# A change to a kernel

A Trainium2 kernel in raw Bass. Each change is traced through the code before it is run; then its result is given, and at the end why.

## The inputs

The reference program's inputs, by name, type and shape:

~~~text
x: float32 [8, 256, 256]
cond_1024: float32 [8, 256]
mask_Bx1x1xS_ff0: float32 [8, 1, 1, 256]
L0_cond_c_attn_w: float32 [256, 768]
L0_cond_c_attn_b: float32 [768]
L0_cond_c_proj_w: float32 [256, 256]
L0_cond_c_proj_b: float32 [256]
L0_cond_uk_w: float32 [256, 256]
L0_cond_uk_b: float32 [256]
L0_cond_uv_w: float32 [256, 256]
L0_cond_uv_b: float32 [256]
L1_cond_W: float32 [256, 512]
L1_cond_b: float32 [256]
L1_cond_alpha: float32 [256]
~~~

## The kernel

This version passes the check below. Parts that the changes do not touch are left out, as marked.

~~~python
import concourse.bass as bass
from concourse import mybir
from contextlib import ExitStack
# ... lines 4 to 9 stand in the diff
P = 128
HIDDEN_SCORE = -30000.0
PAIRS = [(0, 0), (0, 1), (1, 0), (1, 1), (0, 2), (2, 0)]
def build(nc, x, cond, mask, attn_w, attn_b, proj_w, proj_b, uk_w, uk_b, uv_w, uv_b, rec_w, rec_b, alpha, out):
    B, S, E = x.shape
    H, D = 16, 16
    EC = E // P
    TB = S // P
    G = H // 4
    HALF = B // 2
    NQ = HALF * P
    SLOTS = len(PAIRS) * D
    MASK0, SHIFT0, ROWS = SLOTS, SLOTS + 3, SLOTS + 6
    STEP = EC * B
    GS = 16
    NG = S // GS
    QUARTERS = TB * 2
    BATCHES = TB * B
    UNITS = BATCHES * G
    UNITS_0 = B * G
    EARLY = 2
    FIRST = (B + EARLY) * G
    ATT_STEPS = 4 * (UNITS - FIRST)
    VD = D + 1
    ctx = ExitStack()
    with ctx:
        def sb(name, shape, dt=F32):
            return ctx.enter_context(nc.sbuf_tensor(name, shape, dt))
# ... lines 38 to 43 left out
        def view(first, count, pattern=None, **sizes):
            v = region[:, first * NQ:(first + count) * NQ]
            return v.rearrange(pattern, **sizes) if pattern else v
# ... lines 47 to 50 left out
        w_uv = view(7, 1, "p (c e) -> p c e", c=EC)
        ukT = view(8, 1, "p (c e) -> p c e", c=EC)
        uvT = view(9, 2, "p (c n) -> p c n", c=EC)
        parts = view(11, 3).bitcast(BF16).rearrange("p (a i n) -> p a i n", a=2, i=3)
        prob = view(0, 4, "p (a c n) -> p a c n", a=2, c=2)
# ... lines 56 to 79 stand in the diff
        parts_img = sb("parts_img", [P, 3, EC, B], BF16)
        img_full = sb("img_full", [P, EC, B])
        img_rest = sb("img_rest", [P, EC, B])
        mask_parts = sb("mask_parts", [B, 3, S], BF16)
# ... lines 84 to 90 left out
        V = Vflat[:, 0:TB * B * H * VD].rearrange("p (t b h d) -> p t b h d", t=TB, b=B, h=H)
        row_max = sb("row_max", [P, 2, H * HALF])
        shift = sb("shift", [H * HALF, P])
        shift_rest = sb("shift_rest", [H * HALF, P])
# ... lines 95 to 103 stand in the diff
        ones_rows = Hf[0:3, 0:GS].rearrange("p t c -> p (t c)").bitcast(BF16)
        H1 = sb("H1", [P, 2, STEP], F16)
        H2 = sb("H2", [P, 2, STEP], F16)
        gate = sb("gate", [P, 2, STEP, 2])
        arg = sb("arg", [P, 2, STEP, 2])
        def psum(name, shape):
            return ctx.enter_context(nc.psum_tensor(name, shape, F32))
        pG = psum("pG", [P, 2, 512])
# ... lines 112 to 115 left out
        pX = psum("pX", [P, 512])
        scr = {"k": dram("scr_k", [3, E, TB, B * P], BF16), "q": dram("scr_q", [3, E, TB, B * P], BF16)}
        scr_img = dram("scr_img", [3, E, B], BF16)
        scr_mask = dram("scr_mask", [3, TB, B * P], BF16)
        names = """in_x0a in_x0b in_x1 in_cond in_uk in_attn in_small in_uv in_rec in_mask in_proj consts
            tile_full act_tiles dve_tiles kq_hi kq_mid kq_rest kq_low kq_stored0 kq_stored1
            img_hi img_rest_s img_mid img_low img_stored img_stacked vimg_ready
# ... lines 123 to 133 stand in the diff
        def kq_tiles(kind, tb):
            return [(kind, (tb, m, hf), "act") for hf in range(2) for m in range(EC)]
        def v_tiles(tb):
            return [("v", (tb, b), "dve") for b in range(0, B, 2)]
# ... lines 138 to 144 stand in the diff
            return [pS[:, 0, :], pS[:, 1, :], pP[:], pI[:]][n % BANKS]
        def tiles_done(engine, n):
            return sum(t[2] == engine for t in TILES[:n + 1])
# ... lines 148 to 150 left out
        def tile_at(kind, where=None):
            return next(n for n, t in enumerate(TILES) if t[0] == kind and (where is None or t[1] == where))
        SPLITS = [t for t in TILES if t[0] in "kq"]
# ... lines 154 to 186 left out
        SEED_FROM = 8
        YT_FIRST = S // 2 + 24
        @block.sync
        def _(sp):
            def rows_of(b0, b1, tb):
                return x[b0:b1, tb * P:(tb + 1) * P, :].rearrange("b p e -> p b e")
            sp.dma_start(xin[:, 0, 0:HALF], rows_of(0, HALF, 0)).then_inc(s["in_x0a"], 16)
# ... lines 194 to 205 stand in the diff
            sp.dma_start(b_uv[:].rearrange("a (h c) -> a h c", c=32)[:, :, 0:D],
                         uv_b.rearrange("(a h d) -> a h d", a=1, d=D)).then_inc(s["in_small"], 16)
            sp.dma_start(w_uv, uv_w.rearrange("(c p) e -> p c e", p=P)).then_inc(s["in_uv"], 16)
# ... lines 209 to 215 stand in the diff
            def store_split(n):
                kind, (tb, m, hf), _ = SPLITS[n]
                sp.wait_ge(s["kq_hi"], 2 * (n + 1))
                sp.wait_ge(s["kq_mid"], n + 1)
                sp.wait_ge(s["kq_low"], n + 1)
                sp.dma_start(scr[kind][:, m * P:(m + 1) * P, tb, hf * NQ:(hf + 1) * NQ].rearrange("i p n -> p i n"),
                             parts[:, n % 2]).then_inc(s[f"kq_stored{n % 2}"], 16)
            def stack(kind, tb, hf):
                w = 2 * tb + hf
                last = max(n for n, t in enumerate(SPLITS) if t[0] == kind and t[1][0] == tb and t[1][2] == hf)
                wait_stored(sp, last)
                wait_stored(sp, last - 1)
                cols = slice(hf * NQ, (hf + 1) * NQ)
                for i, (pq, pk) in enumerate(PAIRS):
                    src = scr[kind][pk if kind == "k" else pq, :, tb, cols].rearrange("(h d) n -> d h n", d=D)
                    to = slice(i * D, (i + 1) * D)
                    dst = Kst[to, tb, :, cols] if kind == "k" else Qbuf[w % 3][to]
                    sp.dma_start(dst, src).then_inc(s[f"stack_{kind}{w}"], 16)
# ... lines 234 to 242 left out
            sp.wait_ge(s["mask_p"], 4)
# ... lines 244 to 246 left out
            sp.wait_ge(s["img_low"], 1)
# ... lines 248 to 251 left out
            sp.wait_ge(s["mask_stored"], 48)
# ... lines 253 to 255 left out
            sp.wait_ge(s["img_stored"], 16 * EC)
# ... lines 257 to 262 left out
            sp.dma_start(w_rec[:], rec_w.rearrange("(c p) e -> p c e", p=P)).then_inc(s["in_rec"], 16)
            for n in range(8, 11):
                store_split(n)
            wait_tile_empty(sp, tile_at("x", (1, EC - 1, 1)))
            ones(Qbuf[2][MASK0:MASK0 + 3].rearrange("i h (c n) -> i (h c) n", n=ones_n), "ones_q2")
            store_split(11)
            stack("k", 1, 0)
            store_split(12)
            store_split(13)
            stack("k", 1, 1)
# ... lines 273 to 281 stand in the diff
                sp.dma_start(out[b:b + 2, tb * P:(tb + 1) * P, :].rearrange("b p e -> p b e"),
                             y_out[:, n % 2]).then_inc(s[f"out_sent{n % 2}"], 16)
            for half in range(2):
                sp.wait_ge(s[f"out_sent{half}"], 16 * (BATCHES // 4))
        @block.gpsimd
        def _(pool):
            n = 0
            def step(ins):
                ins.then_inc(s["consts"], 1)
                pool.wait_ge(s["consts"], n + 1)
                return 1
            n += step(pool.memset(ident[:], 0.0))
            n += step(pool.affine_select(out=ident[:], in_=ident[:], compare_op=ALU.not_equal, fill=1.0, base=0,
                                         pattern=[[-1, P]], channel_multiplier=1))
            n += step(pool.memset(b_uv[:], 1.0))
            n += step(pool.memset(uvT, 0.0))
            n += step(pool.memset(ones_rows, 1.0))
            n += step(pool.memset(w_proj[:], 0.0))
            n += step(pool.memset(Vflat[:], 1.0))
# ... lines 301 to 308 stand in the diff
                                         fill=HIDDEN_SCORE, base=0, pattern=[[-1, P]], channel_multiplier=1))
            n += step(pool.memset(causal_kq[:], 0.0))
            n += step(pool.affine_select(out=causal_kq[:], in_=causal_kq[:], compare_op=ALU.is_ge,
                                         fill=HIDDEN_SCORE, base=0, pattern=[[1, P]], channel_multiplier=-1))
            n += step(pool.memset(Kimg[SLOTS:P], 1.0))
            n += step(pool.affine_select(out=Kimg[SLOTS:P], in_=Kimg[SLOTS:P], compare_op=ALU.is_ge, fill=0.0,
                                         base=-(SHIFT0 - SLOTS), pattern=[[0, H], [0, B]], channel_multiplier=1))
# ... lines 316 to 318 left out
            for i in range(len(SPLITS)):
# ... lines 320 to 322 left out
                pool.tensor_tensor(parts[:, i % 2, 1], full[:, i % 2], parts[:, i % 2, 0], ALU.subtract
                                   ).then_inc(s["kq_mid"], 1)
            for w in range(QUARTERS):
                pool.wait_ge(s["shift_step"], 5 * (w + 1))
# ... lines 327 to 339 stand in the diff
                    pool.tensor_scalar(zq[:, g % 2, :, k * B:(k + 1) * B, 0], src, 0.5, None, ALU.mult
                                       ).then_inc(s["zq_ready"], 1)
            def add_z(g):
                tb, q0 = (g * GS) // P, (g * GS) % P
                pool.wait_ge(s["h_full"], GS * (g + 1))
                pool.wait_ge(s["zq_ready"], EC * (g + 1))
                for k in range(EC):
                    z = zT[:, k, tb, :, q0:q0 + GS].rearrange("p b q -> p q b")
                    h = Hf[:, (g % 2) * GS:(g % 2 + 1) * GS, k * B:(k + 1) * B]
                    pool.tensor_tensor(z, z, h, ALU.add).then_inc(s["y_ready"], 1)
            halve(0)
            halve(1)
            for g in range(NG):
                if g + 2 < NG:
                    pool.wait_ge(s["h_full"], GS * (g + 1))
# ... lines 355 to 357 left out
        def _(pe):
            pe.wait_ge(s["consts"], 2)
            seen = set()
            def wait_once(name, value=16):
                if (name, value) not in seen:
                    seen.add((name, value))
                    pe.wait_ge(s[name], value)
            def first_stage(n):
# ... lines 366 to 368 left out
                ps = bank(n)
                if kind == "x":
                    tb, k, hf = where
                    wait_once("in_x1" if tb else "in_x0" + "ab"[hf])
                    for i in range(HALF):
                        last = pe.transpose(ps[:, i * P:(i + 1) * P], xin[:, tb, hf * HALF + i, k * P:(k + 1) * P],
                                            ident[:])
                elif kind == "cond":
# ... lines 377 to 392 stand in the diff
                    wait_tile_empty(pe, tile_at("x", (tb, EC - 1, hf)))
                    o = (0 if kind == "q" else E) + m * P
                    for k in range(EC):
                        last = pe.matmul(ps, w_attn[:, k, o:o + P],
                                         xT[:, k, tb, hf * HALF:(hf + 1) * HALF, :].rearrange("p b q -> p (b q)"),
                                         start=(k == 0), stop=(k == EC - 1))
                elif kind == "kimg":
                    wait_tile_empty(pe, tile_at("uk"))
                    for m in range(EC):
                        for k in range(EC):
                            last = pe.matmul(ps[:, m * B:(m + 1) * B], ukT[:, k, m * P:(m + 1) * P], condT[:, k, :],
                                             start=(k == 0), stop=(k == EC - 1), skip_group_check=True)
                elif kind == "v":
                    tb, b0 = where
                    for i in range(2):
                        for k in range(EC):
                            last = pe.matmul(ps[:, i * E:(i + 1) * E], xT[:, k, tb, b0 + i, :],
                                             w_attn[:, k, 2 * E:3 * E], start=(k == 0), stop=(k == EC - 1),
                                             skip_group_check=True)
                elif kind == "vimg":
                    wait_tile_empty(pe, tile_at("uv"))
                    for g in range(G):
                        dst = ps[:, g * B:(g + 1) * B]
                        pe.matmul(dst, b_uv[:, g * P:(g + 1) * P], ones_row[:, 0:B], start=True, stop=False,
                                  skip_group_check=True)
# ... lines 418 to 420 left out
                last.then_inc(s["tile_full"], 1)
            def ring(n):
# ... lines 423 to 425 left out
                if kind == "turn":
                    pe.wait_ge(s["ring_read"], n)
                    pe.transpose(ps[0:H * HALF, 0:P], row_max[:, w % 2, :], ident[:]).then_inc(s["ring_full"], 1)
# ... lines 429 to 451 left out
            def image_scores(n):
# ... lines 453 to 461 left out
                last.then_inc(s["img_full_s"], 1)
            def scores(i):
                n, g = i // G, i % G
                qb, b = batch_of(n)
                if i >= 2:
                    pe.wait_ge(s["prob_ready"], probs_done(i - 1 if qb else i - 2))
                wait_once("shift_sent", 48 * (n // HALF + 1))
# ... lines 469 to 471 left out
                for j in range(4):
                    h = 4 * g + j
                    last = pe.matmul(pS[:, own, j * P:(j + 1) * P], Kst[0:ROWS, qb, h, b * P:(b + 1) * P],
                                     queries(n, h), start=False, stop=True, skip_group_check=True)
                    if qb:
                        last = pe.matmul(pS[:, 1, j * P:(j + 1) * P], Kst[0:ROWS, 0, h, b * P:(b + 1) * P],
                                         queries(n, h), start=True, stop=True, skip_group_check=True)
                last.then_inc(s["score_full"], 1)
            def values(i, heads=range(4)):
                n, g = i // G, i % G
                qb, b = batch_of(n)
                if heads[0] == 0:
                    if g == 0 and n:
                        pe.wait_ge(s["raw_ready"], G * n)
                    pe.wait_ge(s["prob_ready"], probs_done(i))
                for j in heads:
                    for c in range(qb + 1):
                        first = (((qb if c == 0 else 0) * B + b) * H + 4 * g + j) * VD
                        last = pe.matmul(pV[32 * j:32 * j + 32, g * P:(g + 1) * P], Vflat[:, first:first + 32],
                                         prob[:, i % 2, c, j * P:(j + 1) * P], start=(c == 0), stop=(c == qb),
# ... lines 492 to 502 stand in the diff
                if p == 0:
                    pe.wait_ge(s["att_ready"], G * HALF * (w + 1))
                if g == 0:
                    if (w, m) == (QUARTERS - 1, 1):
                        pe.wait_ge(s["img_prob"], BATCHES)
                    elif w or m:
                        pe.wait_ge(s["z_ready"], 2 * (EC * w + m))
                ins = pe.matmul(ps[:], w_proj[:, g, m * P:(m + 1) * P],
                                att[:, w % 2, g, :, :].rearrange("p b q -> p (b q)"),
                                start=(g == 0), stop=(g == G - 1))
                if g == G - 1:
                    ins.then_inc(s["proj_full"], 1)
# ... lines 515 to 524 left out
            pe.wait_ge(s["act_tiles"], tiles_done("act", len(TILES)))
# ... lines 526 to 528 left out
            for i in range(FIRST):
                n, g = i // G, i % G
                scores(i)
                for r in ring_beside_unit(i):
# ... lines 533 to 540 stand in the diff
                    for p in range(EC * G):
                        projection(n // HALF - 1, p)
            def seed(g, i):
# ... lines 544 to 564 stand in the diff
                    last = pe.matmul(pG[:, 0, m * B:(m + 1) * B], whT[:, k, m * P:(m + 1) * P],
                                     Hf[:, 2 * GS - 1, k * B:(k + 1) * B], start=False, stop=True,
                                     skip_group_check=True)
            last.then_inc(s["gate_sum"], 1)
# ... lines 569 to 579 stand in the diff
                                                 skip_group_check=True)
                last.then_inc(s["gate_sum"], 1)
            def rows_back(n, i):
                tb, b0 = n // (B // 2), 2 * (n % (B // 2))
                if i == 0:
                    pe.wait_ge(s["y_ready"], EC * (NG // TB) * (tb + 1))
                    if n >= 2:
                        pe.wait_ge(s["yt_copied"], n - 1)
                    else:
                        pe.wait_ge(s["prob_ready"], probs_done(UNITS - 1))
                ps = pS[:, n % 2, :]
                for k in range(EC):
                    last = pe.transpose(ps[:, i * E + k * P:i * E + (k + 1) * P], zT[:, k, tb, b0 + i, :], ident[:])
                if i:
                    last.then_inc(s["yt_full"], 1)
            for t in range(S):
                g, st = t // GS, t % GS
                if t:
                    step_gates(t)
                if t < ATT_STEPS + 2:
                    i, phase, n, ug = steps_of(t)
                    if phase == 0 and i < UNITS:
                        scores(i)
                    if phase == (1 if i < UNITS else 0):
                        values(i - 1, range(0, 2))
                    if phase == (2 if i < UNITS else 1):
# ... lines 606 to 618 stand in the diff
            for n in range(B // 2, BATCHES // 2):
                for i in range(2):
                    rows_back(n, i)
        @block.scalar
        def _(act):
            for n, (kind, where, who) in enumerate(TILES):
# ... lines 625 to 627 left out
                ps = bank(n)
                if kind == "x":
                    tb, k, hf = where
# ... lines 631 to 652 stand in the diff
                    i = SPLIT_OF[n]
# ... lines 654 to 660 stand in the diff
                        wait_stored(act, i - 2)
                    act.activation(full[:, i % 2], ps, ACT.Identity, bias=b_qk[:, c:c + 1], scale=scale
                                   ).then_inc(s["kq_hi"], 1)
                    act.activation(parts[:, i % 2, 0], ps, ACT.Identity, bias=b_qk[:, c:c + 1], scale=scale
                                   ).then_inc(s["kq_hi"], 1)
                    act.wait_ge(s["kq_hi"], 2 * (i + 1))
                    act.sem_inc(s["act_tiles"], 1)
                elif kind == "kimg":
# ... lines 669 to 671 left out
                    for m in range(EC):
                        act.activation(parts_img[:, 0, m, :], ps[:, m * B:(m + 1) * B], ACT.Identity,
                                       bias=b_uk[:, m:m + 1]).then_inc(s["img_hi"], 1)
                    act.wait_ge(s["img_hi"], 2 * EC)
                    act.sem_inc(s["act_tiles"], 1)
            def weights(i, banks):
                qb = i // UNITS_0
                act.wait_ge(s["score_full"], i + 1)
                if i >= 2:
                    act.wait_ge(s["pv_full"], i - 1)
                for c in banks:
                    act.activation(prob[:, i % 2, c, :], pS[:, c if qb else i % 2, :], ACT.Exp
                                   ).then_inc(s["prob_ready"], 1)
            def image_weights(n):
                act.wait_ge(s["img_full_s"], n + 1)
                if n:
                    act.wait_ge(s["raw_ready"], G * n)
                act.activation(prob_img, pI[:], ACT.Exp).then_inc(s["img_prob"], 1)
# ... lines 690 to 693 left out
            wait_stored(act, len(SPLITS) - 2)
            for i in range(FIRST):
# ... lines 696 to 708 stand in the diff
                act.activation(H1[:, t % 2], arg[:, t % 2, :, 1], ACT.Tanh).then_inc(s["h_hi"], 1)
                if st == 0:
                    if g >= 2:
                        act.wait_ge(s["y_ready"], EC * (g - 1))
                    else:
                        act.wait_ge(s["ones_q2"], 16)
                act.activation(Hf[:, t % (2 * GS), :], arg[:, t % 2, :, 1], ACT.Tanh).then_inc(s["h_full"], 1)
                if t < ATT_STEPS:
                    i, phase, n, ug = steps_of(t)
# ... lines 718 to 721 left out
                if 0 <= t - YT_FIRST < 4 * (B // 2) and (t - YT_FIRST) % 4 == 2:
# ... lines 723 to 726 left out
                    act.activation(y_out[:, rows_out % 2].rearrange("p b e -> p (b e)"), pS[:, rows_out % 2, :],
                                   ACT.Copy).then_inc(s["yt_copied"], 1)
        @block.vector
        def _(dve):
            dve.wait_ge(s["in_mask"], 16)
            dve.tensor_copy(mask_parts[:, 0, :], mask_in).then_inc(s["mask_p"], 1)
            dve.wait_ge(s["mask_p"], 1)
            dve.tensor_tensor(mask_rest, mask_in, mask_parts[:, 0, :], ALU.subtract).then_inc(s["mask_p"], 1)
            dve.wait_ge(s["mask_p"], 2)
            dve.tensor_copy(mask_parts[:, 1, :], mask_rest).then_inc(s["mask_p"], 1)
            dve.wait_ge(s["mask_p"], 3)
            dve.tensor_tensor(mask_parts[:, 2, :], mask_rest, mask_parts[:, 1, :], ALU.subtract
# ... lines 739 to 745 stand in the diff
                ps = bank(n)
                if kind in ("k", "q"):
# ... lines 748 to 766 left out
                elif kind == "v":
                    tb, b0 = where
                    dve.wait_ge(s["tile_full"], n + 1)
                    dve.wait_ge(s["consts"], CONSTS)
                    for i in range(2):
                        ins = dve.tensor_tensor(V[:, tb, b0 + i, :, 0:D],
                                                ps[:, i * E:(i + 1) * E].rearrange("p (h d) -> p h d", h=H),
                                                b_v[:].rearrange("p (h d) -> p h d", h=H), ALU.add)
                    ins.then_inc(s["dve_tiles"], 1)
                elif kind == "vimg":
                    dve.wait_ge(s["tile_full"], n + 1)
                    dve.tensor_copy(Vimg[:].rearrange("p g b -> p (g b)"), ps[:, 0:G * B]
                                    ).then_inc(s["dve_tiles"], 1)
# ... lines 780 to 793 stand in the diff
                if kind == "max":
                    _, _, b, h0, nh = RING[n]
                    cols = 1 + P * (w // 2 + 1)
                    dve.tensor_reduce(row_max[:, w % 2].rearrange("p (h b) -> p h b", b=HALF)[:, h0:h0 + nh, b % HALF],
# ... lines 798 to 815 left out
            def add_image(n, g):
                b = n % B
                if g == 0:
# ... lines 819 to 842 stand in the diff
                dve.wait_ge(s["proj_full"], EC * w + m + 1)
                ps = pI if (w, m) == (QUARTERS - 1, 1) else pP
                z = zT[:, m, qb, b0:b0 + 2, :].rearrange("p b q -> p (b q)")
                dve.scalar_tensor_tensor(z, ps[:, 2 * i * P:2 * (i + 1) * P], b_proj[:, m:m + 1], z,
                                         ALU.add, ALU.add).then_inc(s["z_ready"], 1)
# ... lines 848 to 853 stand in the diff
            wait_stored(dve, len(SPLITS) - 1)
            wait_stored(dve, len(SPLITS) - 2)
            for i in range(FIRST):
                n, g = i // G, i % G
                for r in ring_beside_unit(i):
                    ring(r)
                if g == 0 and n:
# ... lines 861 to 867 stand in the diff
                    for m in range(EC):
                        for c in range(2):
                            add_x(n // HALF - 1, m, c)
            def attention_piece(t, side):
                if t < ATT_STEPS:
                    i, phase, n, ug = steps_of(t)
# ... lines 874 to 891 stand in the diff
            for t in range(S):
                g, st = t // GS, t % GS
                prev = (t + 2 * GS - 1) % (2 * GS)
                pair = zq[:, g % 2, st]
                if t:
                    dve.wait_ge(s["h_full"], t)
                    if t >= 2:
                        dve.wait_ge(s["gate_sum"], t)
                    dve.tensor_tensor(H2[:, (t - 1) % 2], Hf[:, prev, :], H1[:, (t - 1) % 2], ALU.subtract
                                      ).then_inc(s["h_low"], 1)
                if st == 0:
                    dve.wait_ge(s["zq_ready"], EC * (g + 1))
                for k in range(EC):
                    c = slice(k * B, (k + 1) * B)
                    dve.scalar_tensor_tensor(pair[:, c, 1], Hf[:, prev, c], leak[:, k:k + 1], pair[:, c, 0],
                                             ALU.mult, ALU.add).then_inc(s["q_ready"], 1)
                attention_piece(t, 0)
                dve.wait_ge(s["gate_ready"], t + 1)
                dve.wait_ge(s["q_ready"], EC * (t + 1))
                dve.tensor_tensor_scan(arg[:, t % 2].rearrange("p a b -> p (a b)"),
                                       gate[:, t % 2].rearrange("p a b -> p (a b)"),
                                       pair.rearrange("p a b -> p (a b)"), 0.0, ALU.mult, ALU.add
                                       ).then_inc(s["arg_ready"], 1)
                attention_piece(t, 1)
            for n in range(B // 2, BATCHES // 2):
# ... lines 917 to 937 left out
~~~

## The check

Each version is built for the chip and then run in the instruction-level simulator with its race detector on. The run must end, and the outputs must be finite and agree with the reference within bounds. A version can fail by a data race, a semaphore race, a deadlock, NaN or inf, wrong values, a read of memory that it has not written, or a refusal by the build. The simulator fills memory that was never written with NaN and refuses most reads of bytes that still belong to an earlier tile. The race detector takes semaphore waits and drains, with what follows from them, as order. Queue order serves between TensorE's matmuls and transposes, except in the row-tile case below; on another engine it does not order a compute instruction's write after an earlier compute instruction's read, whatever the distance. It also counts as data races, when nothing orders them, two engines on one PSUM bank and 32-partition quadrant, reads included; two matmuls from different row tiles of one tiling mode into one bank and quadrant; and two Pool instructions in which different Q7 cores both read or both write the same 16 partitions, the cores being counted from each operand's start partition. A wait on an engine's compute instruction covers its earlier compute instructions. Most reads of SBUF or PSUM bytes last written under another tensor's name are refused, padding included.

## Change 1, to the kernel above

~~~diff
--- before.py
+++ after.py
@@ -4,6 +4,7 @@
 F32 = mybir.dt.float32
 BF16 = mybir.dt.bfloat16
 F16 = mybir.dt.float16
+I32 = mybir.dt.int32
 ALU = mybir.AluOpType
 ACT = mybir.ActivationFunctionType
 AX_X = mybir.AxisListType.X
@@ -56,24 +57,26 @@
         att = view(4, 8, "p (a g b q) -> p a g b q", a=2, g=G, b=HALF)
         att_raw = view(12, 1)
         prob_img = view(13, 1)
-        att_inv = view(14, 1)
+        inv_rows = view(14, 1)[0:4]
         y_out = view(0, 2, "p (a b e) -> p a b e", a=2, b=2)
         w_proj = sb("w_proj", [P, G, E])
         w_rec = sb("w_rec", [P, EC, 2 * E])
         cond_in = sb("cond_in", [B, E])
-        bias_rows = sb("bias_rows", [5 * EC, P])
-        bias_cols = sb("bias_cols", [P, 5 * EC])
+        bias_rows = sb("bias_rows", [6 * EC, P])
+        bias_cols = sb("bias_cols", [P, 6 * EC])
         b_qk, b_uk = bias_cols[:, 0:2 * EC], bias_cols[:, 2 * EC:3 * EC]
         b_proj, alpha_in = bias_cols[:, 3 * EC:4 * EC], bias_cols[:, 4 * EC:5 * EC]
+        b_gate = bias_cols[:, 5 * EC:6 * EC]
         b_v = sb("b_v", [P, E])
         b_uv = sb("b_uv", [1, G * P])
-        b_rec = sb("b_rec", [1, E])
         ident = sb("ident", [P, P])
         ident_b = sb("ident_b", [P, P], BF16)
         causal_qk = sb("causal_qk", [P, P], BF16)
         causal_kq = sb("causal_kq", [P, P], BF16)
         ones_row = sb("ones_row", [1, P])
-        sel_den = sb("sel_den", [P, P])
+        sel_den = sb("sel_den", [4, P])
+        den = sb("den", [P, 512 * 4 // P])
+        den_inv = sb("den_inv", [P, 512 * 4 // P])
         xT = sb("xT", [P, EC, TB, B, P])
         zT = xT
         condT = sb("condT", [P, EC, B])
@@ -95,9 +98,15 @@
         shift_parts = sb("shift_parts", [H * HALF, 3, P], BF16)
         whT = sb("whT", [P, EC, E])
         wzT = sb("wzT", [P, EC, E])
-        wh_rest = sb("wh_rest", [P, EC * E])
-        mask_in, mask_rest = wh_rest[0:B, 0:S], wh_rest[0:B, S:2 * S]
-        wh_parts = sb("wh_parts", [P, 3, EC, E], BF16)
+        mask_in = sb("mask_in", [B, S])[:]
+        mask_rest = sb("mask_rest", [B, S])[:]
+        wh_parts = sb("wh_parts", [P, 2, EC, E], F16)
+        tops = sb("tops", [P, EC])
+        row_top = sb("row_top", [P, 1])
+        row_scale = sb("row_scale", [P, 1])
+        gate_scale = sb("gate_scale", [P, 1])
+        b_gate_rows = sb("b_gate_rows", [EC, P])
+        sel_gate = sb("sel_gate", [EC, GS * STEP])
         leak = sb("leak", [P, EC])
         zq = w_rec[:].rearrange("p c e -> p (c e)").rearrange("p (a t c i) -> p a t c i", a=2, t=GS, i=2)
         Hf = sb("Hf", [P, 2 * GS, STEP])
@@ -123,11 +132,11 @@
             mask_p mask_stored mask_stacked ones_k ones_q ones_q2
             stack_k0 stack_k1 stack_k2 stack_k3 stack_q0 stack_q1 stack_q2 stack_q3
             ring_full ring_read shift_step shift_sent
-            score_full prob_ready pv_full img_full_s img_prob raw_ready den_full inv_ready att_ready proj_full z_ready
-            wh_split bias_ready b_scaled h0_ready zq_ready y_ready seeded gate_sum gate_ready h_hi h_full h_low
+            score_full prob_ready pv_full img_full_s img_prob raw_ready den_sent den_inverted inv_sent inv_full att_ready proj_full z_ready
+            wh_split bias_ready b_scaled h0_ready top_step w_scaled zq_ready y_ready seeded gate_sum gate_ready h_hi h_full h_low
             q_ready arg_ready yt_full yt_copied out_sent0 out_sent1""".split()
         s = {n: sem(n) for n in names}
-        CONSTS = 19
+        CONSTS = 21
         block = ctx.enter_context(nc.Block())
         def x_tiles(tb):
             return [("x", (tb, k, hf), "act") for hf in range(2) for k in range(EC)]
@@ -138,7 +147,7 @@
         TILES_A = (x_tiles(0) + [("cond", (), "act")] + kq_tiles("k", 0) + kq_tiles("q", 0)
                    + [("uk", (), "act"), ("kimg", (), "act"), ("uv", (), "act"), ("vimg", (), "dve")]
                    + v_tiles(0) + x_tiles(1) + kq_tiles("k", 1))
-        TILES_B = kq_tiles("q", 1) + v_tiles(1) + [("wh", (), "act"), ("wz", (), "act")]
+        TILES_B = kq_tiles("q", 1) + v_tiles(1) + [("wh", (), "act"), ("wz", (), "act"), ("bg", (), "act")]
         TILES = TILES_A + TILES_B
         BANKS = 4
         def bank(n):
@@ -194,12 +203,12 @@
             sp.dma_start(xin[:, 0, HALF:B], rows_of(HALF, B, 0)).then_inc(s["in_x0b"], 16)
             sp.dma_start(w_attn, attn_w.rearrange("(c p) e -> p c e", p=P)).then_inc(s["in_attn"], 16)
             sp.dma_start(cond_in[:], cond).then_inc(s["in_cond"], 16)
-            for row, vec in ((0, attn_b[0:2 * E]), (2 * EC, uk_b), (3 * EC, proj_b), (4 * EC, alpha)):
+            for row, vec in ((0, attn_b[0:2 * E]), (2 * EC, uk_b), (3 * EC, proj_b), (4 * EC, alpha),
+                             (5 * EC, rec_b)):
                 rows = vec.rearrange("(m p) -> m p", p=P)
                 sp.dma_start(bias_rows[row:row + rows.shape[0]], rows).then_inc(s["in_small"], 16)
             sp.dma_start(b_v[:], attn_b[2 * E:3 * E].rearrange("(a e) -> a e", a=1).to_broadcast([P, E])
                          ).then_inc(s["in_small"], 16)
-            sp.dma_start(b_rec[:], rec_b.rearrange("(a e) -> a e", a=1)).then_inc(s["in_small"], 16)
             sp.dma_start(mask_in, mask.rearrange("b i j k -> (b i j) k")).then_inc(s["in_mask"], 16)
             sp.dma_start(w_uk, uk_w.rearrange("(c p) e -> p c e", p=P)).then_inc(s["in_uk"], 16)
             sp.wait_ge(s["consts"], CONSTS)
@@ -209,7 +218,6 @@
             sp.dma_start(xin[:, 1], rows_of(0, B, 1)).then_inc(s["in_x1"], 16)
             ones_n = 2 * GS * STEP
             def ones(dst, name):
-                n = dst.free_size() // ones_n if hasattr(dst, "free_size") else None
                 sp.dma_start(dst, ones_rows[:, None, :].to_broadcast([3, dst.shape[1], ones_n])).then_inc(s[name], 16)
             ones(Kst[SHIFT0:SHIFT0 + 3].rearrange("i t h (c n) -> i (t h c) n", n=ones_n), "ones_k")
             ones(Qst[MASK0:MASK0 + 3].rearrange("i a h (c n) -> i (a h c) n", n=ones_n), "ones_q")
@@ -273,9 +281,20 @@
             store_split(14)
             store_split(15)
             stack("q", 1, 0)
-            sp.wait_ge(s["score_full"], UNITS_0 // 2)
-            sp.wait_ge(s["img_full_s"], HALF)
-            stack("q", 1, 1)
+            for n in range(BATCHES):
+                sp.wait_ge(s["raw_ready"], G * (n + 1))
+                strips = [(slice(j * 32, (j + 1) * 32), j) for j in range(4)]
+                for strip, j in strips:
+                    sp.dma_start(den[strip], att_raw[32 * j + D:32 * j + D + 1].rearrange("o (p c) -> o p c", p=32)
+                                 ).then_inc(s["den_sent"], 16)
+                sp.wait_ge(s["den_inverted"], n + 1)
+                for strip, j in strips:
+                    sp.dma_start(inv_rows[j:j + 1].rearrange("o (p c) -> o p c", p=32), den_inv[strip]
+                                 ).then_inc(s["inv_sent"], 16)
+                if n == HALF - 1:
+                    sp.wait_ge(s["score_full"], UNITS_0 // 2)
+                    sp.wait_ge(s["img_full_s"], HALF)
+                    stack("q", 1, 1)
             for n in range(BATCHES // 2):
                 tb, b = n // (B // 2), 2 * (n % (B // 2))
                 sp.wait_ge(s["yt_copied"], n + 1)
@@ -301,8 +320,13 @@
             n += step(pool.memset(ones_row[:], 1.0))
             n += step(pool.memset(sel_den[:], 0.0))
             sel = sel_den[:].rearrange("p (j c) -> p j c", j=4)
-            n += step(pool.affine_select(out=sel, in_=sel, compare_op=ALU.not_equal, fill=1.0, base=-D,
-                                         pattern=[[-32, 4], [0, 32]], channel_multiplier=1))
+            n += step(pool.affine_select(out=sel, in_=sel, compare_op=ALU.not_equal, fill=1.0, base=0,
+                                         pattern=[[-1, 4], [0, 32]], channel_multiplier=1))
+            n += step(pool.memset(sel_gate[:], 0.0))
+            n += step(pool.affine_select(out=sel_gate[:].rearrange("k (t m b) -> k t m b", t=GS, m=EC),
+                                         in_=sel_gate[:].rearrange("k (t m b) -> k t m b", t=GS, m=EC),
+                                         compare_op=ALU.not_equal, fill=1.0, base=0,
+                                         pattern=[[0, GS], [-1, EC], [0, B]], channel_multiplier=1))
             n += step(pool.tensor_copy(ident_b[:], ident[:]))
             n += step(pool.memset(causal_qk[:], 0.0))
             n += step(pool.affine_select(out=causal_qk[:], in_=causal_qk[:], compare_op=ALU.is_ge,
@@ -327,13 +351,11 @@
                 for i in range(3):
                     pool.dma_start(Qbuf[w % 3][SHIFT0 + i:SHIFT0 + i + 1].rearrange("o h (b q) -> o (h b) q", b=HALF),
                                    shift_parts[:, i, :]).then_inc(s["shift_sent"], 16)
-                if w == QUARTERS - 1:
-                    continue
             def halve(g):
                 tb, q0 = (g * GS) // P, (g * GS) % P
                 if g >= 2:
                     pool.wait_ge(s["arg_ready"], GS * (g - 1))
-                    pool.wait_ge(s["seeded"], 6 * (g - 1))
+                    pool.wait_ge(s["seeded"], 5 * (g - 1))
                 pool.wait_ge(s["z_ready"], 4 * EC * (tb + 1))
                 for k in range(EC):
                     src = zT[:, k, tb, :, q0:q0 + GS].rearrange("p b q -> p q b")
@@ -377,16 +399,21 @@
                     wait_once("in_cond")
                     wait_once("consts", CONSTS)
                     wait_once("in_small", 16 * 7)
-                    pe.transpose(ps[:, STEP:STEP + 5 * EC], bias_rows[:], ident[0:5 * EC, 0:5 * EC])
+                    pe.transpose(ps[:, STEP:STEP + 6 * EC], bias_rows[:], ident[0:6 * EC, 0:6 * EC])
                     for k in range(EC):
                         last = pe.transpose(ps[:, k * B:(k + 1) * B], cond_in[:, k * P:(k + 1) * P], ident[0:B, 0:B])
                 elif kind in ("uk", "uv", "wh", "wz"):
-                    wait_once("in_rec" if kind[0] == "w" else "in_" + kind)
+                    if kind[0] == "w":
+                        wait_once("w_scaled", EC + 1)
+                    else:
+                        wait_once("in_" + kind)
                     w, o = {"uk": (w_uk, 0), "uv": (w_uv, 0), "wh": (w_rec, 0), "wz": (w_rec, E)}[kind]
                     for k in range(EC):
                         for m in range(EC):
                             last = pe.transpose(ps[:, k * E + m * P:k * E + (m + 1) * P],
                                                 w[:, m, o + k * P:o + (k + 1) * P], ident[:])
+                elif kind == "bg":
+                    last = pe.transpose(ps[0:EC, 0:P], b_gate, ident[:])
                 elif kind in ("k", "q"):
                     tb, m, hf = where
                     wait_once("in_attn")
@@ -492,11 +519,11 @@
                                          skip_group_check=True)
                 if heads[-1] == 3:
                     last.then_inc(s["pv_full"], 1)
-            def denominators(n):
-                pe.wait_ge(s["raw_ready"], G * (n + 1))
+            def spread_inverses(n):
+                pe.wait_ge(s["inv_sent"], 64 * (n + 1))
                 if n:
-                    pe.wait_ge(s["inv_ready"], 8 * n)
-                pe.matmul(pX[:], sel_den[:], att_raw, start=True, stop=True).then_inc(s["den_full"], 1)
+                    pe.wait_ge(s["att_ready"], G * n)
+                pe.matmul(pX[:], sel_den[:], inv_rows, start=True, stop=True).then_inc(s["inv_full"], 1)
             def projection(w, p):
                 m, g = p // G, p % G
                 ps = pI if (w, m) == (QUARTERS - 1, 1) else pP
@@ -533,8 +560,8 @@
                     ring(r)
                 if i:
                     values(i - 1)
-                if g == 1 and n:
-                    denominators(n - 1)
+                if g == 2 and n:
+                    spread_inverses(n - 1)
                 if g == 2:
                     image_scores(n)
                 if g == 3 and n % HALF == 0 and n:
@@ -544,21 +571,18 @@
                 dst = pG[:, g % 2, 0:GS * STEP].rearrange("p (t m b) -> p m t b", t=GS, m=EC)
                 if i == 0:
                     pe.wait_ge(s["zq_ready"], EC * (g + 1))
-                    pe.wait_ge(s["b_scaled"], 3)
-                m = i % 2
-                if i < 2:
-                    ins = pe.matmul(dst[:, m], b_rec[:, m * P:(m + 1) * P],
-                                    ones_row[:].rearrange("p (t b) -> p t b", t=GS), start=(i == 0), stop=False,
+                if i == 0:
+                    ins = pe.matmul(pG[:, g % 2, 0:GS * STEP], b_gate_rows[:], sel_gate[:], start=True, stop=False,
                                     skip_group_check=True)
                 else:
-                    k = i // 2 - 1
+                    k, m = (i - 1) // 2, (i - 1) % 2
                     ins = pe.matmul(dst[:, m], wzT[:, k, m * P:(m + 1) * P], zq[:, g % 2, :, k * B:(k + 1) * B, 0],
                                     start=False, stop=True, skip_group_check=True)
                 ins.then_inc(s["seeded"], 1)
             pe.wait_ge(s["h0_ready"], 1)
-            pe.wait_ge(s["wh_split"], 6)
+            pe.wait_ge(s["wh_split"], 3)
             pe.wait_ge(s["ring_read"], len(RING))
-            for i in range(6):
+            for i in range(5):
                 seed(0, i)
             for m in range(EC):
                 for k in range(EC):
@@ -569,11 +593,11 @@
             def step_gates(t):
                 g, st = t // GS, t % GS
                 prev = (t + 1) % 2
-                for part, ready, weights in ((H1, "h_hi", (0, 1, 2)), (H2, "h_low", (0, 1))):
+                for part, ready, weights in ((H1, "h_hi", (0, 1)), (H2, "h_low", (0,))):
                     pe.wait_ge(s[ready], t)
-                    for w in weights:
-                        for m in range(EC):
-                            dst = pG[:, g % 2, st * STEP + m * B:st * STEP + (m + 1) * B]
+                    for m in range(EC):
+                        dst = pG[:, g % 2, st * STEP + m * B:st * STEP + (m + 1) * B]
+                        for w in weights:
                             for k in range(EC):
                                 last = pe.matmul(dst, wh_parts[:, w, k, m * P:(m + 1) * P],
                                                  part[:, prev, k * B:(k + 1) * B], start=False, stop=True,
@@ -606,13 +630,13 @@
                         values(i - 1, range(2, 4))
                     if phase == 3 and ug == 0:
                         image_scores(n)
-                    if phase == 3 and ug == 1:
-                        denominators(n - 1)
-                if t == ATT_STEPS + 4:
-                    denominators(BATCHES - 1)
+                    if phase == 3 and ug == 2:
+                        spread_inverses(n - 1)
+                if t == ATT_STEPS + 8:
+                    spread_inverses(BATCHES - 1)
                 if t in PROJ_AT:
                     projection(*PROJ_AT[t])
-                if g + 1 < NG and SEED_FROM <= st < SEED_FROM + 6:
+                if g + 1 < NG and SEED_FROM <= st < SEED_FROM + 5:
                     seed(g + 1, st - SEED_FROM)
                 if 0 <= t - YT_FIRST < 4 * (B // 2) and (t - YT_FIRST) % 4 < 2:
                     rows_back((t - YT_FIRST) // 4, (t - YT_FIRST) % 4)
@@ -631,22 +655,23 @@
                     dst = xT[:, k, tb, hf * HALF:(hf + 1) * HALF, :].rearrange("p b q -> p (b q)")
                     act.activation(dst, ps, ACT.Copy).then_inc(s["act_tiles"], 1)
                 elif kind == "cond":
-                    act.activation(bias_cols[:], ps[:, STEP:STEP + 5 * EC], ACT.Copy).then_inc(s["bias_ready"], 1)
+                    act.activation(bias_cols[:], ps[:, STEP:STEP + 6 * EC], ACT.Copy).then_inc(s["bias_ready"], 1)
                     act.activation(Hf[:, 2 * GS - 1, :], ps[:, 0:STEP], ACT.Copy).then_inc(s["h0_ready"], 1)
                     act.activation(condT[:].rearrange("p k b -> p (k b)"), ps[:, 0:STEP], ACT.Copy
                                    ).then_inc(s["act_tiles"], 1)
                 elif kind in ("uk", "wz"):
-                    dst = {"uk": ukT, "wz": wzT}[kind]
-                    act.activation(dst[:].rearrange("p k e -> p (k e)") if kind == "wz"
-                                   else dst.rearrange("p k e -> p (k e)"), ps, ACT.Copy).then_inc(s["act_tiles"], 1)
+                    dst = {"uk": ukT, "wz": wzT[:]}[kind]
+                    act.activation(dst.rearrange("p k e -> p (k e)"), ps, ACT.Copy,
+                                   scale=2.0 if kind == "wz" else 1.0).then_inc(s["act_tiles"], 1)
+                elif kind == "bg":
+                    act.activation(b_gate_rows[:], ps[0:EC, 0:P], ACT.Copy).then_inc(s["act_tiles"], 1)
                 elif kind == "uv":
                     act.wait_ge(s["consts"], CONSTS)
                     act.activation(uvT.rearrange("p k (h c) -> p (k h) c", c=32)[:, :, 0:D],
                                    ps.rearrange("p (h d) -> p h d", d=D), ACT.Copy).then_inc(s["act_tiles"], 1)
                 elif kind == "wh":
-                    act.activation(whT[:].rearrange("p k e -> p (k e)"), ps, ACT.Copy, scale=0.5
-                                   ).then_inc(s["wh_split"], 1)
-                    act.activation(wh_parts[:, 0].rearrange("p k e -> p (k e)"), ps, ACT.Copy, scale=0.5
+                    act.activation(whT[:].rearrange("p k e -> p (k e)"), ps, ACT.Copy).then_inc(s["wh_split"], 1)
+                    act.activation(wh_parts[:, 0].rearrange("p k e -> p (k e)"), ps, ACT.Copy
                                    ).then_inc(s["act_tiles"], 1)
                 elif kind in ("k", "q"):
                     tb, m, hf = where
@@ -654,7 +679,7 @@
                     c = m if kind == "q" else EC + m
                     scale = 0.25 if kind == "q" else 1.0
                     if i == 0:
-                        act.wait_ge(s["b_scaled"], 3)
+                        act.wait_ge(s["b_scaled"], 2)
                     if i >= 2:
                         act.wait_ge(s["kq_mid"], i - 1)
                         act.wait_ge(s["kq_rest"], i - 1)
@@ -696,13 +721,14 @@
                 weights(i, range(i // UNITS_0 + 1))
                 if i % G == 2:
                     image_weights(i // G)
+            act.wait_ge(s["b_scaled"], 3)
             for t in range(S):
                 g, st = t // GS, t % GS
                 act.wait_ge(s["gate_sum"], t + 1)
                 if t >= 2:
                     act.wait_ge(s["arg_ready"], t - 1)
-                act.activation(gate[:, t % 2, :, 1], pG[:, g % 2, st * STEP:(st + 1) * STEP], ACT.Tanh
-                               ).then_inc(s["gate_ready"], 1)
+                act.activation(gate[:, t % 2, :, 1], pG[:, g % 2, st * STEP:(st + 1) * STEP], ACT.Tanh,
+                               scale=gate_scale[:, 0:1]).then_inc(s["gate_ready"], 1)
                 act.wait_ge(s["arg_ready"], t + 1)
                 if t >= 2:
                     act.wait_ge(s["h_low"], t - 1)
@@ -739,7 +765,6 @@
                               ).then_inc(s["mask_p"], 1)
             dve.wait_ge(s["bias_ready"], 1)
             dve.tensor_scalar(b_qk[:, 0:EC], b_qk[:, 0:EC], 0.25, None, ALU.mult).then_inc(s["b_scaled"], 1)
-            dve.tensor_scalar(b_rec[:], b_rec[:], 0.5, None, ALU.mult).then_inc(s["b_scaled"], 1)
             dve.tensor_scalar(leak[:], alpha_in, -1.0, 1.0, ALU.mult, ALU.add).then_inc(s["b_scaled"], 1)
             def first_stage(n):
                 kind, where, who = TILES[n]
@@ -780,14 +805,29 @@
                 elif kind == "wh":
                     dve.wait_ge(s["act_tiles"], tiles_done("act", n))
                     dve.wait_ge(s["wh_split"], 1)
-                    dve.wait_ge(s["mask_p"], 4)
-                    w = [wh_parts[:, i].rearrange("p k e -> p (k e)") for i in range(3)]
-                    dve.tensor_tensor(wh_rest[:], whT[:].rearrange("p k e -> p (k e)"), w[0], ALU.subtract
-                                      ).then_inc(s["wh_split"], 1)
-                    dve.wait_ge(s["wh_split"], 2)
-                    dve.tensor_copy(w[1], wh_rest[:]).then_inc(s["wh_split"], 1)
-                    dve.wait_ge(s["wh_split"], 3)
-                    dve.tensor_tensor(w[2], wh_rest[:], w[1], ALU.subtract).then_inc(s["wh_split"], 3)
+                    w = [wh_parts[:, i].rearrange("p k e -> p (k e)") for i in range(2)]
+                    dve.tensor_tensor(w[1], whT[:].rearrange("p k e -> p (k e)"), w[0], ALU.subtract
+                                      ).then_inc(s["wh_split"], 2)
+            def scale_rows():
+                dve.wait_ge(s["in_rec"], 16)
+                dve.tensor_reduce(tops[:], w_rec[:, :, 0:E], AX_X, ALU.max, apply_absolute_value=True
+                                  ).then_inc(s["top_step"], 1)
+                dve.wait_ge(s["top_step"], 1)
+                dve.tensor_scalar(row_top[:], tops[:, 0:1], tops[:, 1:2], 2.0 ** -60, ALU.max, ALU.max
+                                  ).then_inc(s["top_step"], 1)
+                dve.wait_ge(s["top_step"], 2)
+                bits = row_top[:].bitcast(I32)
+                dve.tensor_scalar(bits, bits, 0x7F800000, None, ALU.bitwise_and).then_inc(s["top_step"], 1)
+                dve.wait_ge(s["top_step"], 3)
+                dve.tensor_scalar(row_top[:], row_top[:], 2.0 ** -14, None, ALU.mult).then_inc(s["top_step"], 1)
+                dve.wait_ge(s["top_step"], 4)
+                dve.reciprocal(row_scale[:], row_top[:]).then_inc(s["top_step"], 1)
+                dve.tensor_scalar(gate_scale[:], row_top[:], 0.5, None, ALU.mult).then_inc(s["b_scaled"], 1)
+                dve.wait_ge(s["top_step"], 5)
+                for m in range(EC):
+                    dve.tensor_scalar(w_rec[:, m], w_rec[:, m], row_scale[:, 0:1], None, ALU.mult
+                                      ).then_inc(s["w_scaled"], 1)
+                dve.tensor_scalar(b_gate, b_gate, row_scale[:, 0:1], None, ALU.mult).then_inc(s["w_scaled"], 1)
             def ring(n):
                 kind, w = RING[n][:2]
                 dve.wait_ge(s["ring_full"], n + 1)
@@ -819,24 +859,21 @@
                     dve.wait_ge(s["pv_full"], G * (n + 1))
                     dve.wait_ge(s["img_prob"], n + 1)
                     if n:
-                        dve.wait_ge(s["den_full"], n)
                         dve.wait_ge(s["att_ready"], G * n)
                 c = slice(g * P, (g + 1) * P)
                 dve.scalar_tensor_tensor(att_raw[:, c], prob_img[:, c], Vimg[:, g, b:b + 1], pV[:, c],
                                          ALU.mult, ALU.add).then_inc(s["raw_ready"], 1)
-            def invert(n, first, count=1):
-                if first == 0:
-                    dve.wait_ge(s["den_full"], n + 1)
-                c = slice(first * 64, (first + count) * 64)
-                dve.reciprocal(att_inv[:, c], pX[:, c]).then_inc(s["inv_ready"], count)
+            def invert(n):
+                dve.wait_ge(s["den_sent"], 64 * (n + 1))
+                dve.reciprocal(den_inv[:], den[:]).then_inc(s["den_inverted"], 1)
             def divide(n, g):
                 w = n // HALF
-                dve.wait_ge(s["inv_ready"], 8 * n + 2 * (g + 1))
                 if g == 0:
+                    dve.wait_ge(s["inv_full"], n + 1)
                     if w >= 2:
                         dve.wait_ge(s["proj_full"], EC * (w - 1))
                 c = slice(g * P, (g + 1) * P)
-                dve.tensor_tensor(att[:, w % 2, g, n % HALF, :], att_raw[:, c], att_inv[:, c], ALU.mult
+                dve.tensor_tensor(att[:, w % 2, g, n % HALF, :], att_raw[:, c], pX[:, c], ALU.mult
                                   ).then_inc(s["att_ready"], 1)
             def add_x(w, m, i):
                 qb, b0 = w // 2, (w % 2) * HALF + 2 * i
@@ -848,6 +885,8 @@
             for n in range(len(TILES_A)):
                 first_stage(n)
             for n in range(len(TILES_B)):
+                if n == 4:
+                    scale_rows()
                 first_stage(len(TILES_A) + n)
                 for r in ring_beside_tile(n):
                     ring(r)
@@ -861,7 +900,8 @@
                     for c in range(G):
                         add_image(n - 1, c)
                 if g == 1 and n:
-                    invert(n - 1, 0, 8)
+                    invert(n - 1)
+                if g == 3 and n:
                     for c in range(G):
                         divide(n - 1, c)
                 if g == 3 and n % HALF == 0 and n:
@@ -874,18 +914,17 @@
                     for at, first in (((0, 3), 0), ((1, 0), 2)):
                         if (ug, phase) == at:
                             add_image(n - 1, first + side)
-                    k = 4 * ug + phase - 8
-                    if k >= 0 and side == 0:
-                        invert(n - 1, k)
-                    if k >= 0 and k % 2 == 1 and side == 1:
-                        divide(n - 1, k // 2)
+                    if (ug, phase) == (2, 0) and side == 0:
+                        invert(n - 1)
+                    if ug == 3 and side == 1:
+                        divide(n - 1, phase)
                 k = t - ATT_STEPS
                 if k in (2, 3):
                     add_image(BATCHES - 1, 2 * (k - 2) + side)
-                if 5 <= k < 9:
-                    invert(BATCHES - 1, 2 * (k - 5) + side)
-                if 6 <= k < 10 and side == 0:
-                    divide(BATCHES - 1, k - 6)
+                if k == 6 and side == 0:
+                    invert(BATCHES - 1)
+                if 8 <= k < 10:
+                    divide(BATCHES - 1, 2 * (k - 8) + side)
                 if t in Z_AT and side == 1:
                     add_x(*Z_AT[t])
             dve.wait_ge(s["h0_ready"], 1)
~~~

### Trace

1. The hunks in order, with B=8, S=E=256, EC=TB=2, G=4, HALF=4, NQ=512, STEP=16, UNITS=64, FIRST=40, ATT_STEPS=96.
- I32 is added.
- `att_inv` becomes `inv_rows` (4 partitions of region view 14); bias_rows and bias_cols grow to 12; b_rec goes; sel_den becomes [4,P]; den and den_inv [P,16] are new.
- wh_rest becomes mask_in and mask_rest; wh_parts becomes two F16 parts; tops, row_top, row_scale, gate_scale, b_gate_rows and sel_gate are new.
- Semaphores: den_full and inv_ready go; den_sent, den_inverted, inv_sent, inv_full, top_step, w_scaled come; CONSTS=21.
- Tile "bg" is appended.
- SP loads rec_b into bias_rows and gains a loop of 16 trips around `stack("q", 1, 1)`.
- Pool builds sel_den and sel_gate; halve waits on 5 seeds per group.
- PE: cond transpose of 12 rows, w_scaled wait, bg, spread_inverses, five seeds, fewer step products.
- ACT: scales, bg copy, gate_scale. DVE: scale_rows, invert and divide rescheduled.

2. Counts. Pool gains memset and affine_select for sel_gate: 19+2=21. in_small: five bias loads, b_v, b_uv give 7·16, as waited. Bias rows fill 0-3, 4-5, 6-7, 8-9, 10-11, so the 12-row transpose reads no unwritten row. b_scaled is now b_qk, leak, gate_scale. ACT waits 2 before k tiles, hence leak is covered too, and 3 before the steps. Four more semaphores stay far from the 256 on the core, of which some are reserved, as far as the printed names go. SBUF growth is about nil: b_rec and a wh part leave, sel_gate and b_gate_rows come.

3. Row scaling. SP loads w_rec before `store_split(8)`; DVE waits `in_rec` at TILES_B n=4, after its last q tile. Could SP's load depend on something after that? It depends on earlier splits, masks and image parts, all from tiles before n=4. No cycle. In scale_rows each reader follows a wait: tops after 1, row_top after 2, 3, 4, row_scale after 5. gate_scale reads row_top, which nobody writes again. w_rec and b_gate are scaled in place by 2+1 increments, and PE waits `EC + 1` = 3 before wh, with wz and bg behind it.

4. Is the mask legal? `bitwise_and` on an int32 view with 0x7F800000. The Trainium skill's page on DVE scalar operands says raw-bit mode takes an immediate as a raw 32-bit pattern; the builder's encoding of the Python integer is not visible. With the mask, row_top is 2^e with 2^e ≤ max < 2^(e+1); times 2^-14, reciprocal 2^(14-e). Scaled wh has absolute value below 2^15, inside F16. The floor 2^-60 keeps the reciprocal finite for a zero row.

5. Algebra of the gate. One scale per partition serves both m, and pG holds channel m·128+p in partition p, so `scale=gate_scale[:, 0:1]` fits. Before: 0.5·wh·h + wz·(z/2) + 0.5·b. After: (wh·h + 2wz·(z/2) + b)·scale·(0.5/scale). Equal. Step 0 uses whT, unhalved and scaled alike. Two F16 parts carry about 22 bits; the dropped part 1 × H2 is near 2^-22 relative. That is finer than what bf16 parts 0 and 1 gave H2. Values close.

6. wh_split: ACT +1, DVE +2, PE waits 3. DVE waits `act_tiles` and wh_split 1 before reading whT and part 0. mask_rest no longer shares memory with the residual, so the removed mask_p wait has nothing left to guard.

7. Tile bg. TILES_A has 29 entries, so wh, wz, bg are 37, 38, 39, with bg in bank 3, pI. Its predecessor there is v tile 35. The generic empty wait is left out, but applies to each n. PE later waits `tiles_done("act", len(TILES))`, which includes bg, before image_scores writes pI. Transposing [128,2] gives [2,128], all of b_gate_rows written.

8. Seeds. sel_gate[k,t,m,b]=1 where k=m; K=2 matmul with start=True covers all 256 columns, setting their bits; the four wz matmuls then add. i=1..4 gives (k,m)=(0,0),(0,1),(1,0),(1,1). st 8..12 holds all five. halve(2) waits seeded 5: group 0 done. The last, g=15, waits 70 = groups 0..13. Right. The reordered step loop only changes the order of the matmuls between the two m, not the order of additions into one element.

9. Denominators. The four DMAs read partitions 16, 48, 80, 112 of att_raw, 512 values each, into 32×16 blocks; den is fully written before the reciprocal. Partition is dim 0 with count 1, later steps stay in the row, as the DMA page asks. The return writes inv_rows[j]. sel_den[p,(j c)]=1 at p=j, so pX rows 32j..32j+31 take the inverse of head j. The tensor shapes [32,16] and [1,32,16] resemble the shift DMA, which pairs [1,64,128] with [64,128].

10. Reuse, batch n to n+1. den: SP waits den_inverted n+1 before its next writes. den_inv: DVE reaches invert(n+1) after divide(n), which waited inv_full n+1, which followed inv_sent 64(n+1). inv_rows: the next write waits den_inverted n+2, behind that same inv_full. att_raw: add_image waits att_ready G·n, whose divide followed the DMAs' completion. pX: spread waits att_ready G·n. All four transfers must finish for 64, and no later increment can come before that wait, so partial DMA increments cannot meet it. divide has one PSUM input only.

11. Loop order, first stage. n=1: DVE adds batch 0 at i=4, inverts at i=5, divides at i=7; PE spreads at i=6. Of these DVE steps, PE's spread at i=6 needs only the one at i=5. At i=19 PE projects after att_ready 16; DVE divides batch 3 at i=19 before add_x. No cycle there.

12. Scan stage. For t=0, n=10, batch 9 is handled: add at (0,3),(1,0), invert at (2,0), spread at (2,3), divides at (3,0..3) side 1. Last batch: add t=98,99, invert t=102, spread t=104 after `step_gates(104)`, divides at t=104,105. DVE's side 0 at 104 waits for that matmul, and step_gates(104) needs of DVE only H2, already issued. The final divide is in the same step as before, t=105, but on side 1; a projection in PE's step 105 would still be met, since gate_sum for 105 precedes it.

13. `stack("q", 1, 1)` now waits for more. Before: score_full 16 and img_full_s 4. Now also SP trip n=3: raw_ready 16 (DVE i=16) and den_inverted 4 (DVE i=17). If a w=3 ring entry stands beside unit 16 or 17, PE waits for stack_q3 while DVE waits ring_full before invert(3), a deadlock. RING and ring_beside_unit are left out. The old wait already put w=3 after unit 15; w=2 entries, needed only at unit 32, precede them over 40 units. A start before 18 is not shown. This stays open.

14. Weighing: every printed count, reuse and formula agrees. The riskiest new access is the inv_rows rewrite by DMA, closed by `dve.wait_ge(s["inv_full"], n + 1)` ahead of the next den_inverted. What remains is the hidden placement of the w=3 ring (deadlock) and the integer immediate. The forecast is that the version passes.

Verdict before the run: it passes the check (chance of passing: 76 in 100).

### Result

The version passed the check.

## Why change 1 passed

A near version failed with a data race:

~~~text
PsumBankConflict: PSUM bank conflict (core 0): Activation READ(pG) and the earlier PE WRITE(pG) both use PSUM bank 0, partitions 0-31, and nothing orders them: the earlier instruction is PE instruction #1640 and engine Activation is only synchronized with PE instructions through #1638.
Prior Instruction I-2705 :  PE Matmult out=[dt.float32@pG_set+8:[[1024, 128], [1, 8]]] in=[dt.float32@Hf_set+504:[[512, 128], [1, 8]], dt.float32@whT_set+384:[[512, 128], [1, 128]]] start_tensor_calc=False stop_tensor_calc=True tile_size=(128, 128) tile_position=(0, 0)  update:S[gate_sum]++1
[cut]
~~~

From that version to this one (the hunks that bear on the fault; 18 others are left out):

~~~diff
--- before.py
+++ after.py
@@ -576,5 +590,5 @@
                                      Hf[:, 2 * GS - 1, k * B:(k + 1) * B], start=False, stop=True,
                                      skip_group_check=True)
-                last.then_inc(s["gate_sum"], 1)
+            last.then_inc(s["gate_sum"], 1)
             def step_gates(t):
                 g, st = t // GS, t % GS
@@ -589,6 +603,5 @@
                                                  part[:, prev, k * B:(k + 1) * B], start=False, stop=True,
                                                  skip_group_check=True)
-                        if part is H2:
-                            last.then_inc(s["gate_sum"], 1)
+                last.then_inc(s["gate_sum"], 1)
             def rows_back(n, i):
                 tb, b0 = n // (B // 2), 2 * (n % (B // 2))
@@ -707,14 +722,12 @@
                 if i % G == 2:
                     image_weights(i // G)
+            act.wait_ge(s["b_scaled"], 3)
             for t in range(S):
                 g, st = t // GS, t % GS
-                for m in range(EC):
-                    act.wait_ge(s["gate_sum"], EC * t + m + 1)
-                    if t >= 2 and m == 0:
-                        act.wait_ge(s["arg_ready"], t - 1)
-                    act.activation(gate[:, t % 2, m * B:(m + 1) * B, 1],
-                                   pG[:, g % 2, st * STEP + m * B:st * STEP + (m + 1) * B], ACT.Tanh,
-                                   bias=b_gate[:, m:m + 1], scale=gate_scale[:, m:m + 1]
-                                   ).then_inc(s["gate_ready"], 1)
+                act.wait_ge(s["gate_sum"], t + 1)
+                if t >= 2:
+                    act.wait_ge(s["arg_ready"], t - 1)
+                act.activation(gate[:, t % 2, :, 1], pG[:, g % 2, st * STEP:(st + 1) * STEP], ACT.Tanh,
+                               scale=gate_scale[:, 0:1]).then_inc(s["gate_ready"], 1)
                 act.wait_ge(s["arg_ready"], t + 1)
                 if t >= 2:
@@ -922,5 +936,5 @@
                     dve.wait_ge(s["h_full"], t)
                     if t >= 2:
-                        dve.wait_ge(s["gate_sum"], EC * t)
+                        dve.wait_ge(s["gate_sum"], t)
                     dve.tensor_tensor(H2[:, (t - 1) % 2], Hf[:, prev, :], H1[:, (t - 1) % 2], ALU.subtract
                                       ).then_inc(s["h_low"], 1)
~~~

The easiest place to break is the recurrence on `pG`. PE accumulates both gate halves (m=0 and m=1) of step t in bank `g % 2`, and ACT reads that bank with Tanh. Here `last.then_inc(s["gate_sum"], 1)` stands after both m loops. `act.wait_ge(s["gate_sum"], t + 1)` therefore covers every write of the step, and one Tanh with `scale=gate_scale[:, 0:1]` reads all 16 columns. PE writes the bank again only after `pe.wait_ge(s[ready], t)` on `h_hi`, which ACT increments after its gate read. Later seeds go to the other bank.

The near version incremented once per m, and ACT waited `EC * t + m + 1`. At t=0 the m=0 read was released at 1. Likely that is the read in the message: ACT was synchronized through PE #1638, while PE #1640 wrote `pG_set+8` from `whT_set+384`, the k=1, m=1 product. The columns differ, but the bank is one.

The deciding rule is in the message and the check, and the Trainium skill's PSUM page agrees: two engines on one bank and 32-partition quadrant collide even at disjoint columns. One scale per row, shared by both m, and the bias seeded through `sel_gate` are what let a single activation serve both halves.

The trace in hindsight. Step 5 has one false sentence: what is now dropped for H2 is coarser, not finer, than before. The old bf16 parts 0 and 1 gave H2 about 16 bits of the weight, so the dropped part 2 × H2 was near 2^-27 relative, while F16 part 0 alone gives about 11 bits and drops near 2^-22. The outputs still stayed within bounds. The recounts hold: bg is tile 39 in bank 3, halve(15) waits 70, and the last divides fall at t=104 and 105.

Coverage is incomplete. No step tested ACT's read of `pG` against PE's writes in the same bank. Step 5 noted that one scale serves both m but drew only algebra from it, and step 14 ranked the `inv_rows` rewrite as riskiest.

Steps 7 and 13 rested on left-out lines: the generic empty wait, and RING with ring_beside_unit. Step 4 left the integer immediate's encoding open. The pass settles in the simulator that the w=3 ring placement does not deadlock and that the mask builds with values in bounds; it says nothing about the chip.

To carry over. When a change alters how a PSUM result is handed from TensorE to ScalarE, check that the awaited increment follows the last write to that bank and quadrant, not only to the columns read.
